# A change to a kernel

A Trainium2 kernel in raw Bass. Each change is traced through the code before it is run; then its result is given, and at the end why.

## The inputs

The reference program's inputs, by name, type and shape:

~~~text
r_user_features: int32 [512, 1]
r_candidate_features: int32 [512, 1]
r_recent_features: int32 [512, 50]
L0_rec_user_emb: float32 [12500, 128]
L0_rec_cand_emb: float32 [2500, 128]
L0_rec_recent_emb: float32 [50, 2500, 128]
L0_rec_gru_W_ih: float32 [384, 128]
L0_rec_gru_W_hh: float32 [384, 128]
L0_rec_gru_b_ih: float32 [384]
L0_rec_gru_b_hh: float32 [384]
L0_rec_att_W1: float32 [512, 32]
L0_rec_att_b1: float32 [32]
L0_rec_att_a1: float32 []
L0_rec_att_W2: float32 [32, 32]
L0_rec_att_b2: float32 [32]
L0_rec_att_a2: float32 []
L0_rec_att_W3: float32 [32, 1]
L0_rec_att_b3: float32 [1]
L0_rec_aug_Wr: float32 [256, 128]
L0_rec_aug_br: float32 [128]
L0_rec_aug_Wu: float32 [256, 128]
L0_rec_aug_bu: float32 [128]
L0_rec_aug_Wh: float32 [256, 128]
L0_rec_aug_bh: float32 [128]
L0_rec_dnn_W1: float32 [384, 128]
L0_rec_dnn_b1: float32 [128]
L0_rec_bn1_g: float32 [128]
L0_rec_bn1_b: float32 [128]
L0_rec_dnn_a1: float32 []
L0_rec_dnn_W2: float32 [128, 64]
L0_rec_dnn_b2: float32 [64]
L0_rec_bn2_g: float32 [64]
L0_rec_bn2_b: float32 [64]
L0_rec_dnn_a2: float32 []
L0_rec_dnn_W3: float32 [64, 1]
L0_rec_dnn_b3: float32 [1]
~~~

## The kernel

This version passes the check below. Parts that the changes do not touch are left out, as marked.

~~~python
import concourse.bass as bass
from concourse import mybir
from contextlib import ExitStack
B = 512
P = 128
NC = B // P
T = 50
CANDS = 2500
USERS = 12500
H2 = 64
A = 32
G = P // A
LAG = 5
FIRST = LAG + 1
RING = 8
AHEAD = 4
LOOPS = (T - FIRST - AHEAD) // RING
WHOLE = T - LAG
HALVES = (slice(0, B // 2), slice(B // 2, B))
EPS = 1e-5
(IH_R, IH_Z, IH_N, HH_R, HH_Z, HH_N, AUG_R, AUG_U, AUG_H, BN1_G, BN1_B, ATT_B1, ATT_B2,
 BN2_G, BN2_B, ATT_A1, ATT_A2, DNN_A1, DNN_A2, ATT_B3, DNN_B3, SMALL) = range(22)
(W_IR, W_IZ, W_IN, W_HR, W_HZ, W_HN, W_ARX, W_AUX, W_AHX, W_ARH, W_AUH, W_AHH,
 W_DU, W_DC, W_DH, WEIGHTS) = range(16)
SPLIT = W_ARH
INPUT = W_IN + 1
def recommender(nc, recent_idx, user_idx, cand_idx, user_emb, cand_emb, recent_emb,
# ... lines 28 to 31 left out
    ALU = mybir.AluOpType
    ACT = mybir.ActivationFunctionType
    with ExitStack() as ctx:
        def sb(name, shape, dt=fp32):
            return ctx.enter_context(nc.sbuf_tensor(name, shape, dt))
        def sem(name):
            return ctx.enter_context(nc.semaphore(name))
# ... lines 39 to 41 left out
        sm = sb("sm", [P, SMALL])
        bias_r = sb("bias_r", [P, 1])
        bias_z = sb("bias_z", [P, 1])
        att_nb2 = sb("att_nb2", [P, 1])
        att_na2 = sb("att_na2", [P, 1])
# ... lines 47 to 51 left out
        d2 = sb("d2", [P, H2])
        d3 = sb("d3", [H2, 1])
# ... lines 54 to 65 left out
        fix_rows = sb("fix_rows", [P, 2, NC, P])
        x_hi = sb("x_hi", [P, 2, B], fp32r)
        x_lo = sb("x_lo", [P, 2, B], fp32r)
        user_t = sb("user_t", [P, B])
        cand_t = sb("cand_t", [P, B])
        h = sb("h", [P, RING, B])
        h_hi = sb("h_hi", [P, RING, B], fp32r)
        h_lo = sb("h_lo", [P, RING, B], fp32r)
# ... lines 74 to 81 left out
        att_c = sb("att_c", [P, B])
        att_v1 = sb("att_v1", [P, B])
        att_n1 = sb("att_n1", [P, B])
        att_o1 = sb("att_o1", [P, B])
        att_p2 = sb("att_p2", [P, B])
        att_n2 = sb("att_n2", [P, B])
        att_o2 = sb("att_o2", [P, B])
        score = sb("score", [G, B])
        score_all = sb("score_all", [P, 2, G, B])
        score_dram = nc.dram_tensor("score_dram", [G, B], fp32, kind="Internal").ap()
        ah = sb("ah", [P, 2, B])
        ar = sb("ar", [P, B])
        au = sb("au", [P, B])
        su = sb("su", [P, B])
        rh = sb("rh", [P, B])
        hhat = sb("hhat", [P, B])
        keep = sb("keep", [P, B])
        take = sb("take", [P, B])
        dy = sb("dy", [P, B])
        dn = sb("dn", [P, B])
        dz1 = sb("dz1", [P, B])
        dz2 = sb("dz2", [H2, B])
        stats = sb("stats", [P, 6])
        aggr = sb("aggr", [P, 2])
        eps = sb("eps", [P, 1])
        pace = sb("pace", [P, 1])
        table_touch = sb("table_touch", [P, 1])
        std = sb("std", [P, 1])
        rstd = sb("rstd", [P, 1])
        gain = sb("gain", [P, 1])
        offset = sb("offset", [P, 1])
        ones = sb("ones", [1, B])
        bias_rows = sb("bias_rows", [1, P + H2])
        y = sb("y", [1, B])
        def bank(name):
            return ctx.enter_context(nc.psum_tensor(name, [P, B], fp32))
        ps_r, ps_z, ps_nx, ps_nh = bank("ps_r"), bank("ps_z"), bank("ps_nx"), bank("ps_nh")
        ps_x, ps_att, ps_au = bank("ps_x"), bank("ps_att"), bank("ps_au")
        ps_a = bank("ps_a")
        fix_idx_loaded, input_w_loaded, rest_w_loaded = map(
            sem, ("fix_idx_loaded", "input_w_loaded", "rest_w_loaded"))
        idx_loaded, small_loaded, w_loaded, att_loaded, dnn_loaded = map(
            sem, ("idx_loaded", "small_loaded", "w_loaded", "att_loaded", "dnn_loaded"))
# ... lines 125 to 127 left out
        fix_gathered = [sem("user_gathered"), sem("cand_gathered")]
# ... lines 129 to 132 left out
        fix_turned, fix_copied, cand_done, att_c_ready, att_w_ready = map(
            sem, ("fix_turned", "fix_copied", "cand_done", "att_c_ready", "att_w_ready"))
        x_turned, x_hi_ready, x_lo_ready = map(sem, ("x_turned", "x_hi_ready", "x_lo_ready"))
# ... lines 136 to 138 left out
        h_ready, h_hi_ready, h_lo_ready, hc_ready = map(sem, ("h_ready", "h_hi_ready", "h_lo_ready", "hc_ready"))
        att1_done, att2_done, att3_done = map(sem, ("att1_done", "att2_done", "att3_done"))
        v1_ready, n1_ready, o1_ready, p2_ready, n2_ready, o2_ready = map(
            sem, ("v1_ready", "n1_ready", "o1_ready", "p2_ready", "n2_ready", "o2_ready"))
        score_ready, score_stored = map(sem, ("score_ready", "score_stored"))
        spread = [sem(f"spread{j}") for j in range(G)]
        ar_done, au_done, ah_done = map(sem, ("ar_done", "au_done", "ah_done"))
        ar_ready, au_ready, hhat_ready = map(sem, ("ar_ready", "au_ready", "hhat_ready"))
        rh_ready, su_ready, keep_ready, take_ready, ah_ready, constants_set, dnn_made = map(
            sem, ("rh_ready", "su_ready", "keep_ready", "take_ready", "ah_ready", "constants_set", "dnn_made"))
        dnn1_done, dnn2_done, dnn3_done, dnn_step, var_ready, std_ready, y_ready, stored = map(
            sem, ("dnn1_done", "dnn2_done", "dnn3_done", "dnn_step", "var_ready", "std_ready", "y_ready", "stored"))
        def col(c, parts=P):
            return sm[0:parts, c:c + 1]
        def exists(i, k):
            return 0 <= RING * i + k < T if isinstance(i, int) else True
        def count(eng, semaphore, value):
            if not isinstance(value, int) or value > 0:
                eng.wait_ge(semaphore, value)
        def ends_group(i, k):
            return exists(i, k) and (k % G == G - 1 or (isinstance(i, int) and RING * i + k == T - 1))
        def scores_at_once(i, k):
            return ends_group(i, k - 1) and exists(i, k) and not opening(i, k)
        def scores_later(i, k):
            return ends_group(i, k - 2) and not scores_at_once(i, k - 1)
        def group(i, k):
            return (RING // G) * i + k // G
        def opening(i, k):
            return isinstance(i, int) and RING * i + k < LAG
        def pieces(gru):
            if gru:
                return ((slice(0, B), ps_a, ps_a),)
            return (HALVES[0], ps_a, ps_nh), (HALVES[1], ps_z, ps_nx)
        def aug_count(s, piece=1):
            if isinstance(s, int) and s >= WHOLE:
                return WHOLE + 2 * (s - WHOLE) + piece + 1
            return s + 1
        def run(eng, step):
            for k in range(FIRST):
                step(0, k)
            with eng.Fori(0, LOOPS) as i:
                for k in range(FIRST, FIRST + RING):
                    step(i, k)
            for k in range(FIRST, T + LAG - RING * LOOPS):
                step(LOOPS, k)
        block = ctx.enter_context(nc.Block())
        @block.sync
        def _(sp):
            sp.dma_start(idx_raw[:, 0:T, :], recent_idx).then_inc(idx_loaded, 16)
            sp.dma_start(fix_raw[:, 0, :], user_idx).then_inc(fix_idx_loaded, 16)
            sp.dma_start(fix_raw[:, 1, :], cand_idx).then_inc(fix_idx_loaded, 16)
            sp.dma_start(w[:, 0:INPUT, :], weights[:, 0:INPUT, :]).then_inc(input_w_loaded, 16)
            sp.dma_start(w[:, INPUT:SPLIT, :], weights[:, INPUT:SPLIT, :]).then_inc(w_loaded, 16)
            sp.dma_start(sm[:], small).then_inc(small_loaded, 16)
            sp.dma_start(w[:, SPLIT:WEIGHTS, :], weights[:, SPLIT:WEIGHTS, :]).then_inc(rest_w_loaded, 16)
            sp.dma_start(w1[:], att_w1).then_inc(att_loaded, 16)
            sp.dma_start(d2[:], dnn_w2).then_inc(dnn_loaded, 16)
            sp.dma_start(d3[:], dnn_w3).then_inc(dnn_loaded, 16)
            sp.dma_start(bias_rows[:], dnn_bias).then_inc(dnn_loaded, 16)
            sp.wait_ge(diag_cleared, 2)
            for j in range(G):
                block_j = slice(A * j, A * (j + 1))
                sp.dma_start(w2_diag[block_j, block_j], att_w2).then_inc(att_loaded, 16)
                sp.dma_start(w3_diag[block_j, j:j + 1], att_w3).then_inc(att_loaded, 16)
            for g in range(-(-T // G)):
                sp.wait_ge(score_ready, g + 1)
                for j in range(G):
                    count(sp, spread[j], 16 * g)
                sp.dma_start(score_dram, score[:]).then_inc(score_stored, 16)
                sp.wait_ge(score_stored, 16 * g + 16)
                count(sp, su_ready, G * g - G)
                for j in range(min(G, T - G * g)):
                    sp.dma_start(score_all[:, g % 2, j, :], score_dram[j:j + 1, :].broadcast_to([P, B]))\
                        .then_inc(spread[j], 16)
            sp.wait_ge(y_ready, 1)
            sp.dma_start(out, y[:]).then_inc(stored, 16)
            sp.wait_ge(stored, 16)
        @block.gpsimd
        def _(pool):
# ... lines 218 to 251 left out
            def step(i, k):
                t = RING * i + k
                if (k + 1) % AHEAD == 0 and exists(i, k + 1 + AHEAD):
                    place_indices(i, k + 1 + AHEAD)
                    pool.wait_ge(idx_copied, (RING // AHEAD) * i + (k + 1) // AHEAD + 2)
                if exists(i, k + AHEAD):
                    if not opening(i, k):
                        pool.wait_ge(h_ready, t)
                        count(pool, paced, t - LAG)
                        nc.gpsimd.tensor_tensor(pace[:], identity[:, 0:1], identity[:, 0:1], ALU.mult).then_inc(paced, 1)
                    elif k == AHEAD:
                        pool.wait_ge(h_ready, 1)
                    gather(i, k + AHEAD)
                if isinstance(i, int) and t == T - AHEAD:
                    gather_fixed(0, user_emb)
            run(pool, step)
        @block.scalar
        def _(act):
            def split_x(i, k):
                act.wait_ge(x_turned, RING * i + k + 1)
                nc.scalar.activation(x_hi[:, k % 2, :], ps_x[:], ACT.Copy).then_inc(x_hi_ready, 1)
            act.wait_ge(constants_set, 1)
            nc.scalar.activation(table_touch[:], eps[:], ACT.Sigmoid).then_inc(table_loaded, 1)
            act.wait_ge(table_loaded, 1)
            split_x(0, 0)
            act.wait_ge(small_loaded, 16)
            act.wait_ge(bias_ready, 4)
            def make_score(g):
                act.wait_ge(att3_done, g + 1)
                count(act, score_stored, 16 * g)
                nc.scalar.activation(score[:], ps_att[0:G, :], ACT.Sigmoid, bias=col(ATT_B3, G))\
                    .then_inc(score_ready, 1)
            def step(i, k):
                t = RING * i + k
                s = t - LAG
                gru, aug = exists(i, k), exists(i, k - LAG)
                if isinstance(i, int) and t == T:
                    act.wait_ge(fix_turned, 2)
                    nc.scalar.activation(user_t[:], ps_x[:], ACT.Copy).then_inc(fix_copied, 1)
                if gru:
                    act.wait_ge(r_done, t + 1)
                    nc.scalar.activation(r[:], ps_r[:], ACT.Sigmoid, bias=bias_r[:]).then_inc(r_ready, 1)
                if opening(i, k) and k == G - 1:
                    act.wait_ge(fix_turned, 1)
                    nc.scalar.activation(cand_t[:], ps_att[:], ACT.Copy).then_inc(fix_copied, 1)
                if scores_later(i, k):
# ... lines 298 to 305 left out
                if gru:
                    act.wait_ge(n_pre_ready, t + 1)
                    nc.scalar.activation(n[:], n_pre[:], ACT.Tanh, bias=col(IH_N)).then_inc(n_ready, 1)
                if opening(i, k) and k < LAG - 1:
                    split_x(i, k + 2)
                if aug:
                    for p, (cols, reset, _) in enumerate(pieces(gru)):
                        act.wait_ge(ar_done, aug_count(s, p))
                        nc.scalar.activation(ar[:, cols], reset[:, cols], ACT.Sigmoid, bias=col(AUG_R)).then_inc(ar_ready, 1)
                if aug:
                    act.wait_ge(au_done, s + 1)
                    nc.scalar.activation(au[:], ps_au[:], ACT.Sigmoid, bias=col(AUG_U)).then_inc(au_ready, 1)
                if gru:
                    act.wait_ge(h_ready, t + 1)
                    nc.scalar.activation(h_hi[:, k % RING, :], h[:, k % RING, :], ACT.Copy).then_inc(h_hi_ready, 1)
                if ends_group(i, k - 1):
                    act.wait_ge(att2_done, group(i, k - 1) + 1)
                    nc.scalar.activation(att_p2[:], ps_att[:], ACT.Relu, bias=col(ATT_B2)).then_inc(p2_ready, 1)
                    nc.scalar.activation(att_n2[:], ps_att[:], ACT.Relu, bias=att_nb2[:], scale=-1.0).then_inc(n2_ready, 1)
                if aug:
                    for p, (cols, _, candidate) in enumerate(pieces(gru)):
                        act.wait_ge(ah_done, aug_count(s, p))
                        nc.scalar.activation(hhat[:, cols], candidate[:, cols], ACT.Tanh, bias=col(AUG_H))\
                            .then_inc(hhat_ready, 1)
                if scores_at_once(i, k):
                    make_score(group(i, k - 1))
            run(act, step)
            for layer, parts in ((0, P), (1, H2)):
                act.wait_ge(var_ready, layer + 1)
                nc.scalar.activation(std[0:parts], aggr[0:parts, 1:2], ACT.Sqrt, bias=eps[0:parts]).then_inc(std_ready, 1)
        @block.vector
        def _(dve):
            nc.vector.memset(eps[:], EPS).then_inc(constants_set, 1)
            nc.vector.memset(idx_all[:], 0).then_inc(idx_step, 1)
            nc.vector.memset(h[:, RING - 1, :], 0.0).then_inc(gru_zeroed, 1)
# ... lines 341 to 371 left out
            def split_x(i, k):
                dve.wait_ge(x_hi_ready, RING * i + k + 1)
                nc.vector.tensor_tensor(x_lo[:, k % 2, :], ps_x[:], x_hi[:, k % 2, :].bitcast(fp32),
                                        ALU.subtract).then_inc(x_lo_ready, 1)
# ... lines 376 to 382 left out
            for j in range(G):
                last = nc.vector.tensor_tensor(w1_c[:, j, :], w1[:, 1, :], w1[:, 2, :], ALU.subtract)
            last.then_inc(att_w_ready, 1)
            split_x(0, 0)
            def product(i, k):
                dve.wait_ge(h_ready, RING * i + k + 1)
                nc.vector.tensor_tensor(hc[:, k % G, :], h[:, k % RING, :], cand_t[:], ALU.mult).then_inc(hc_ready, 1)
            def step(i, k):
                t = RING * i + k
                s = t - LAG
                gru, aug = exists(i, k), exists(i, k - LAG)
# ... lines 394 to 406 left out
                if gru:
# ... lines 408 to 413 left out
                    nc.vector.scalar_tensor_tensor(out=zn[:], in0=z[:], scalar=1.0, in1=n[:],
                                                   op0=ALU.subtract, op1=ALU.mult).then_inc(zn_ready, 1)
                if ends_group(i, k - 1):
                    g = group(i, k - 1)
                    dve.wait_ge(att1_done, g + 1)
                    if isinstance(i, int) and g == 0:
                        dve.wait_ge(att_c_ready, 1)
                    nc.vector.tensor_tensor(att_v1[:], ps_att[:], att_c[:], ALU.add).then_inc(v1_ready, 1)
                if aug:
                    old = ah[:, (k - LAG - 1) % 2, :]
                    for p, (cols, _, _) in enumerate(pieces(gru)):
                        dve.wait_ge(ar_ready, aug_count(s, p))
                        count(dve, ah_ready, aug_count(s - 1))
                        nc.vector.tensor_tensor(rh[:, cols], ar[:, cols], old[:, cols], ALU.mult).then_inc(rh_ready, 1)
                if ends_group(i, k - 1):
                    dve.wait_ge(v1_ready, g + 1)
                    nc.vector.tensor_scalar(att_n1[:], att_v1[:], 0.0, col(ATT_A1), ALU.min, ALU.mult).then_inc(n1_ready, 1)
                    dve.wait_ge(n1_ready, g + 1)
                    nc.vector.scalar_tensor_tensor(out=att_o1[:], in0=att_v1[:], scalar=0.0, in1=att_n1[:],
                                                   op0=ALU.max, op1=ALU.add).then_inc(o1_ready, 1)
                if gru:
                    dve.wait_ge(zh_ready, t + 1)
                    dve.wait_ge(zn_ready, t + 1)
                    nc.vector.tensor_tensor(h[:, slot, :], zh[:], zn[:], ALU.subtract).then_inc(h_ready, 1)
                if opening(i, k) and k < LAG - 1:
                    split_x(i, k + 2)
                if gru:
                    dve.wait_ge(h_ready, t + 1)
                    dve.wait_ge(h_hi_ready, t + 1)
                    nc.vector.tensor_tensor(h_lo[:, slot, :], h[:, slot, :], h_hi[:, slot, :].bitcast(fp32),
                                            ALU.subtract).then_inc(h_lo_ready, 1)
                if opening(i, k) and k == G - 1:
                    product(i, 1)
                    dve.wait_ge(cand_done, 1)
                    nc.vector.tensor_scalar(att_c[:], ps_au[:], col(ATT_B1), None, ALU.add).then_inc(att_c_ready, 1)
                    product(i, 2)
                if ends_group(i, k - 1):
                    dve.wait_ge(p2_ready, g + 1)
                    dve.wait_ge(n2_ready, g + 1)
                    nc.vector.scalar_tensor_tensor(out=att_o2[:], in0=att_n2[:], scalar=att_na2[:], in1=att_p2[:],
                                                   op0=ALU.mult, op1=ALU.add).then_inc(o2_ready, 1)
                if aug:
                    new = ah[:, (k - LAG) % 2, :]
                    dve.wait_ge(spread[(k - LAG) % G], 16 * group(i, k - LAG) + 16)
                    dve.wait_ge(au_ready, s + 1)
                    nc.vector.tensor_tensor(su[:], au[:], score_all[:, ((k - LAG) // G) % 2, (k - LAG) % G, :],
                                            ALU.mult).then_inc(su_ready, 1)
                    for p, (cols, _, _) in enumerate(pieces(gru)):
                        dve.wait_ge(su_ready, s + 1)
                        nc.vector.scalar_tensor_tensor(out=keep[:, cols], in0=su[:, cols], scalar=1.0, in1=old[:, cols],
                                                       op0=ALU.subtract, op1=ALU.mult).then_inc(keep_ready, 1)
                    for p, (cols, _, _) in enumerate(pieces(gru)):
                        dve.wait_ge(hhat_ready, aug_count(s, p))
                        nc.vector.tensor_tensor(take[:, cols], su[:, cols], hhat[:, cols], ALU.mult).then_inc(take_ready, 1)
                    for p, (cols, _, _) in enumerate(pieces(gru)):
                        dve.wait_ge(keep_ready, aug_count(s, p))
                        dve.wait_ge(take_ready, aug_count(s, p))
                        nc.vector.tensor_tensor(new[:, cols], take[:, cols], keep[:, cols], ALU.subtract).then_inc(ah_ready, 1)
                if gru and not (opening(i, k) and k < G - 1):
                    if k % G == 0:
                        dve.wait_ge(att1_done, group(i, k))
                    product(i, k)
            run(dve, step)
            done = 0
            def link(ins):
                nonlocal done
                done += 1
                ins.then_inc(dnn_step, 1)
                dve.wait_ge(dnn_step, done)
            for layer, (parts, ps, ready, g_, b_, a, dst) in enumerate((
                    (P, ps_r, dnn1_done, BN1_G, BN1_B, DNN_A1, dz1),
                    (H2, ps_att, dnn2_done, BN2_G, BN2_B, DNN_A2, dz2))):
                on = slice(0, parts)
                dve.wait_ge(ready, 1)
                link(nc.vector.bn_stats(stats[on], ps[on]))
                nc.vector.bn_aggr(aggr[on], stats[on]).then_inc(var_ready, 1)
                dve.wait_ge(std_ready, layer + 1)
                link(nc.vector.reciprocal(rstd[on], std[on]))
                link(nc.vector.tensor_tensor(gain[on], rstd[on], col(g_, parts), ALU.mult))
                link(nc.vector.scalar_tensor_tensor(out=offset[on], in0=aggr[on, 0:1], scalar=gain[on],
                                                    in1=col(b_, parts), op0=ALU.mult, op1=ALU.subtract))
                for cols in HALVES:
                    link(nc.vector.tensor_scalar(dy[on, cols], ps[on, cols], gain[on], offset[on], ALU.mult, ALU.subtract))
                    link(nc.vector.tensor_scalar(dn[on, cols], dy[on, cols], 0.0, col(a, parts), ALU.min, ALU.mult))
                    nc.vector.scalar_tensor_tensor(out=dst[on, cols], in0=dy[on, cols], scalar=0.0, in1=dn[on, cols],
                                                   op0=ALU.max, op1=ALU.add).then_inc(dnn_made, 1)
            dve.wait_ge(dnn3_done, 1)
            nc.vector.tensor_scalar(y[:], ps_x[0:1, :], col(DNN_B3, 1), None, ALU.add).then_inc(y_ready, 1)
        @block.tensor
        def _(pe):
            mm = nc.tensor.matmul
            def turn(src, ps, semaphore):
                for c in range(NC):
                    last = nc.tensor.transpose(ps[:, c * P:(c + 1) * P], src[:, c, :], identity[:])
                last.then_inc(semaphore, 1)
# ... lines 509 to 511 left out
            def exact(ps, block_, hi, lo, start, stop, cols=slice(0, B)):
                mm(ps[:, cols], w_hi[:, block_, :], hi[:, cols], start=start, stop=False)
                mm(ps[:, cols], w_lo[:, block_, :], hi[:, cols], start=False, stop=False)
                return mm(ps[:, cols], w_hi[:, block_, :], lo[:, cols], start=False, stop=stop)
# ... lines 516 to 548 left out
            def attention_3(i, k):
                pe.wait_ge(o2_ready, group(i, k) + 1)
                mm(ps_att[0:G, :], w3_diag[:], att_o2[:], start=True, stop=True).then_inc(att3_done, 1)
# ... lines 552 to 575 left out
            def steady_step(i, k):
# ... lines 577 to 609 left out
                pe.wait_ge(rh_ready, s + 1)
                mm(ps_a[:], w[:, W_AHH, :], rh[:], start=False, stop=True).then_inc(ah_done, 1)
                if exists(i, k + 2):
                    pe.wait_ge(x_lo_ready, t + 2)
                    turn_x(i, k + 2)
                if scores_at_once(i, k):
                    attention_3(i, k - 1)
            def closing_step(i, k):
                t = RING * i + k
                s = t - LAG
                halves = pieces(False)
                old = ah[:, (k - LAG - 1) % 2, :]
                state_hi, state_lo = h_hi[:, (k - LAG) % RING, :], h_lo[:, (k - LAG) % RING, :]
                if t == T:
                    pe.wait_ge(fix_gathered[0], 16 * NC)
                    turn(fix_rows[:, 0], ps_x, fix_turned)
                if t == T + 1:
                    pe.wait_ge(fix_copied, 2)
                    pe.wait_ge(dnn_loaded, 48)
                    pe.wait_ge(constants_set, 2)
                    mm(ps_r[:], bias_rows[:, 0:P], ones[:], start=True, stop=False)
                    mm(ps_r[:], w[:, W_DU, :], user_t[:], start=False, stop=False)
                    mm(ps_r[:], w[:, W_DC, :], cand_t[:], start=False, stop=False)
                pe.wait_ge(au_ready, s)
                exact(ps_au, W_AUX, state_hi, state_lo, True, False)
                if scores_later(i, k):
                    attention_3(i, k - 2)
                pe.wait_ge(hhat_ready, WHOLE)
                pe.wait_ge(ar_ready, aug_count(s - 1))
                for cols, reset, _ in halves:
                    exact(reset, W_ARX, state_hi, state_lo, True, False, cols)
                if ends_group(i, k - 1):
                    attention_1(i, k - 1)
                for p, (cols, reset, _) in enumerate(halves):
                    pe.wait_ge(ah_ready, aug_count(s - 1, p))
                    mm(reset[:, cols], w[:, W_ARH, :], old[:, cols], start=False, stop=True).then_inc(ar_done, 1)
                    last = mm(ps_au[:, cols], w[:, W_AUH, :], old[:, cols], start=False, stop=p == 1)
                last.then_inc(au_done, 1)
                pe.wait_ge(hhat_ready, aug_count(s - 1))
                for cols, _, candidate in halves:
                    exact(candidate, W_AHX, state_hi, state_lo, True, False, cols)
                for p, (cols, _, candidate) in enumerate(halves):
                    pe.wait_ge(rh_ready, aug_count(s, p))
                    mm(candidate[:, cols], w[:, W_AHH, :], rh[:, cols], start=False, stop=True).then_inc(ah_done, 1)
                if ends_group(i, k - 1):
                    attention_2(i, k - 1)
            def step(i, k):
                if opening(i, k):
                    opening_step(i, k)
                elif exists(i, k):
                    steady_step(i, k)
                else:
                    closing_step(i, k)
            run(pe, step)
            pe.wait_ge(score_ready, -(-T // G))
            mm(ps_att[0:H2, :], bias_rows[:, P:P + H2], ones[:], start=True, stop=False)
            for p, cols in enumerate(HALVES):
                pe.wait_ge(ah_ready, aug_count(T - 1, p))
                last = mm(ps_r[:, cols], w[:, W_DH, :], ah[:, (T - 1) % 2, cols], start=False, stop=p == 1)
            last.then_inc(dnn1_done, 1)
            for p, cols in enumerate(HALVES):
                pe.wait_ge(dnn_made, p + 1)
                last = mm(ps_att[0:H2, cols], d2[:], dz1[:, cols], start=False, stop=p == 1)
            last.then_inc(dnn2_done, 1)
            for p, cols in enumerate(HALVES):
                pe.wait_ge(dnn_made, p + 3)
                last = mm(ps_x[0:1, cols], d3[:], dz2[:, cols], start=True, stop=True)
            last.then_inc(dnn3_done, 1)
def kernel(**inputs):
    import numpy as np
    import concourse.bacc as bacc
    from concourse.bass_utils import run_bass_kernel_spmd
    x = {name.replace("L0_rec_", ""): np.asarray(a) for name, a in inputs.items()}
    def rows_of(a, n):
        return a.reshape(n, P, a.shape[1]).transpose(1, 0, 2)
# ... lines 685 to 696 left out
    for c, a in ((IH_R, x["gru_b_ih"][0:P]), (IH_Z, x["gru_b_ih"][P:2 * P]), (IH_N, x["gru_b_ih"][2 * P:]),
# ... lines 698 to 700 left out
                 (ATT_B1, np.tile(x["att_b1"], G)), (ATT_B2, np.tile(x["att_b2"], G)),
# ... lines 702 to 724 left out
    aps = {name: nc.dram_tensor(name, a.shape, mybir.dt.from_np(a.dtype), kind="ExternalInput").ap()
           for name, a in arrays.items()}
    out = nc.dram_tensor("out", (1, B), mybir.dt.float32, kind="ExternalOutput").ap()
# ... lines 728 to 731 left out
~~~

## The check

Each version is built for the chip and then run in the instruction-level simulator with its race detector on. The run must end, and the outputs must be finite and agree with the reference within bounds. A version can fail by a data race, a semaphore race, a deadlock, NaN or inf, wrong values, a read of memory that it has not written, or a refusal by the build. The simulator fills memory that was never written with NaN and refuses most reads of bytes that still belong to an earlier tile. The race detector takes semaphore waits and drains, with what follows from them, as order. Queue order serves between TensorE's matmuls and transposes, except in the row-tile case below; on another engine it does not order a compute instruction's write after an earlier compute instruction's read, whatever the distance. It also counts as data races, when nothing orders them, two engines on one PSUM bank and 32-partition quadrant, reads included; two matmuls from different row tiles of one tiling mode into one bank and quadrant; and two Pool instructions in which different Q7 cores both read or both write the same 16 partitions, the cores being counted from each operand's start partition. A wait on an engine's compute instruction covers its earlier compute instructions. Most reads of SBUF or PSUM bytes last written under another tensor's name are refused, padding included.

## Change 1, to the kernel above

~~~diff
--- before.py
+++ after.py
@@ -97,10 +97,11 @@
         hhat = sb("hhat", [P, B])
         keep = sb("keep", [P, B])
         take = sb("take", [P, B])
-        dy = sb("dy", [P, B])
-        dn = sb("dn", [P, B])
-        dz1 = sb("dz1", [P, B])
-        dz2 = sb("dz2", [H2, B])
+        dnn_p = sb("dnn_p", [P, B])
+        dnn_n = sb("dnn_n", [P, B])
+        d2_n = sb("d2_n", [P, H2])
+        d3_n = sb("d3_n", [H2, 1])
+        dnn_na = sb("dnn_na", [P, 2])
         stats = sb("stats", [P, 6])
         aggr = sb("aggr", [P, 2])
         eps = sb("eps", [P, 1])
@@ -110,6 +111,8 @@
         rstd = sb("rstd", [P, 1])
         gain = sb("gain", [P, 1])
         offset = sb("offset", [P, 1])
+        minus = sb("minus", [P, 1])
+        shift = sb("shift", [P, 1])
         ones = sb("ones", [1, B])
         bias_rows = sb("bias_rows", [1, P + H2])
         y = sb("y", [1, B])
@@ -144,6 +147,7 @@
         spread = [sem(f"spread{j}") for j in range(G)]
         ar_done, au_done, ah_done = map(sem, ("ar_done", "au_done", "ah_done"))
         ar_ready, au_ready, hhat_ready = map(sem, ("ar_ready", "au_ready", "hhat_ready"))
+        norm_ready, d_n_ready, dnn_na_ready = map(sem, ("norm_ready", "d_n_ready", "dnn_na_ready"))
         rh_ready, su_ready, keep_ready, take_ready, ah_ready, constants_set, dnn_made = map(
             sem, ("rh_ready", "su_ready", "keep_ready", "take_ready", "ah_ready", "constants_set", "dnn_made"))
         dnn1_done, dnn2_done, dnn3_done, dnn_step, var_ready, std_ready, y_ready, stored = map(
@@ -165,22 +169,19 @@
             return (RING // G) * i + k // G
         def opening(i, k):
             return isinstance(i, int) and RING * i + k < LAG
-        def pieces(gru):
-            if gru:
-                return ((slice(0, B), ps_a, ps_a),)
-            return (HALVES[0], ps_a, ps_nh), (HALVES[1], ps_z, ps_nx)
+        reset_of, update_of, candidate_of = (ps_a, ps_z), (ps_au, ps_x), (ps_nh, ps_nx)
         def aug_count(s, piece=1):
             if isinstance(s, int) and s >= WHOLE:
                 return WHOLE + 2 * (s - WHOLE) + piece + 1
             return s + 1
-        def run(eng, step):
+        def run(eng, step, closing_step):
             for k in range(FIRST):
                 step(0, k)
             with eng.Fori(0, LOOPS) as i:
                 for k in range(FIRST, FIRST + RING):
                     step(i, k)
             for k in range(FIRST, T + LAG - RING * LOOPS):
-                step(LOOPS, k)
+                (step if exists(LOOPS, k) else closing_step)(LOOPS, k)
         block = ctx.enter_context(nc.Block())
         @block.sync
         def _(sp):
@@ -264,7 +265,7 @@
                     gather(i, k + AHEAD)
                 if isinstance(i, int) and t == T - AHEAD:
                     gather_fixed(0, user_emb)
-            run(pool, step)
+            run(pool, step, lambda i, k: None)
         @block.scalar
         def _(act):
             def split_x(i, k):
@@ -276,6 +277,10 @@
             split_x(0, 0)
             act.wait_ge(small_loaded, 16)
             act.wait_ge(bias_ready, 4)
+            def hidden_2(g):
+                act.wait_ge(att2_done, g + 1)
+                nc.scalar.activation(att_p2[:], ps_att[:], ACT.Relu, bias=col(ATT_B2)).then_inc(p2_ready, 1)
+                nc.scalar.activation(att_n2[:], ps_att[:], ACT.Relu, bias=att_nb2[:], scale=-1.0).then_inc(n2_ready, 1)
             def make_score(g):
                 act.wait_ge(att3_done, g + 1)
                 count(act, score_stored, 16 * g)
@@ -285,7 +290,7 @@
                 t = RING * i + k
                 s = t - LAG
                 gru, aug = exists(i, k), exists(i, k - LAG)
-                if isinstance(i, int) and t == T:
+                if isinstance(i, int) and t == T - 1:
                     act.wait_ge(fix_turned, 2)
                     nc.scalar.activation(user_t[:], ps_x[:], ACT.Copy).then_inc(fix_copied, 1)
                 if gru:
@@ -309,30 +314,53 @@
                 if opening(i, k) and k < LAG - 1:
                     split_x(i, k + 2)
                 if aug:
-                    for p, (cols, reset, _) in enumerate(pieces(gru)):
-                        act.wait_ge(ar_done, aug_count(s, p))
-                        nc.scalar.activation(ar[:, cols], reset[:, cols], ACT.Sigmoid, bias=col(AUG_R)).then_inc(ar_ready, 1)
-                if aug:
+                    act.wait_ge(ar_done, s + 1)
+                    nc.scalar.activation(ar[:], ps_a[:], ACT.Sigmoid, bias=col(AUG_R)).then_inc(ar_ready, 1)
                     act.wait_ge(au_done, s + 1)
                     nc.scalar.activation(au[:], ps_au[:], ACT.Sigmoid, bias=col(AUG_U)).then_inc(au_ready, 1)
                 if gru:
                     act.wait_ge(h_ready, t + 1)
                     nc.scalar.activation(h_hi[:, k % RING, :], h[:, k % RING, :], ACT.Copy).then_inc(h_hi_ready, 1)
                 if ends_group(i, k - 1):
-                    act.wait_ge(att2_done, group(i, k - 1) + 1)
-                    nc.scalar.activation(att_p2[:], ps_att[:], ACT.Relu, bias=col(ATT_B2)).then_inc(p2_ready, 1)
-                    nc.scalar.activation(att_n2[:], ps_att[:], ACT.Relu, bias=att_nb2[:], scale=-1.0).then_inc(n2_ready, 1)
+                    hidden_2(group(i, k - 1))
                 if aug:
-                    for p, (cols, _, candidate) in enumerate(pieces(gru)):
-                        act.wait_ge(ah_done, aug_count(s, p))
-                        nc.scalar.activation(hhat[:, cols], candidate[:, cols], ACT.Tanh, bias=col(AUG_H))\
-                            .then_inc(hhat_ready, 1)
+                    act.wait_ge(ah_done, s + 1)
+                    nc.scalar.activation(hhat[:], ps_a[:], ACT.Tanh, bias=col(AUG_H)).then_inc(hhat_ready, 1)
                 if scores_at_once(i, k):
                     make_score(group(i, k - 1))
-            run(act, step)
-            for layer, parts in ((0, P), (1, H2)):
+            def closing_gate(dst, bank, done, ready, s, p, bias):
+                cols = HALVES[p]
+                act.wait_ge(done, aug_count(s, p))
+                nc.scalar.activation(dst[:, cols], bank[p][:, cols], ACT.Sigmoid, bias=bias).then_inc(ready, 1)
+            def closing_candidate(s, p):
+                cols = HALVES[p]
+                act.wait_ge(ah_done, aug_count(s, p))
+                nc.scalar.activation(hhat[:, cols], candidate_of[p][:, cols], ACT.Tanh, bias=col(AUG_H))\
+                    .then_inc(hhat_ready, 1)
+            def closing_step(i, k):
+                t = RING * i + k
+                s = t - LAG
+                if t > T:
+                    closing_candidate(s - 1, 1)
+                closing_gate(ar, reset_of, ar_done, ar_ready, s, 0, col(AUG_R))
+                closing_gate(au, update_of, au_done, au_ready, s, 0, col(AUG_U))
+                if scores_later(i, k):
+                    make_score(group(i, k - 2))
+                closing_candidate(s, 0)
+                closing_gate(ar, reset_of, ar_done, ar_ready, s, 1, col(AUG_R))
+                if ends_group(i, k - 1):
+                    hidden_2(group(i, k - 1))
+                closing_gate(au, update_of, au_done, au_ready, s, 1, col(AUG_U))
+                if s == T - 1:
+                    closing_candidate(s, 1)
+            run(act, step, closing_step)
+            for layer, (parts, ps) in enumerate(((P, ps_r), (H2, ps_att))):
+                on = slice(0, parts)
                 act.wait_ge(var_ready, layer + 1)
-                nc.scalar.activation(std[0:parts], aggr[0:parts, 1:2], ACT.Sqrt, bias=eps[0:parts]).then_inc(std_ready, 1)
+                nc.scalar.activation(std[on], aggr[on, 1:2], ACT.Sqrt, bias=eps[on]).then_inc(std_ready, 1)
+                act.wait_ge(norm_ready, layer + 1)
+                nc.scalar.activation(dnn_p[on], ps[on], ACT.Relu, bias=shift[on], scale=gain[on]).then_inc(dnn_made, 1)
+                nc.scalar.activation(dnn_n[on], ps[on], ACT.Relu, bias=offset[on], scale=minus[on]).then_inc(dnn_made, 1)
         @block.vector
         def _(dve):
             nc.vector.memset(eps[:], EPS).then_inc(constants_set, 1)
@@ -387,6 +415,20 @@
             def product(i, k):
                 dve.wait_ge(h_ready, RING * i + k + 1)
                 nc.vector.tensor_tensor(hc[:, k % G, :], h[:, k % RING, :], cand_t[:], ALU.mult).then_inc(hc_ready, 1)
+            def hidden_1_sum(g):
+                dve.wait_ge(att1_done, g + 1)
+                nc.vector.tensor_tensor(att_v1[:], ps_att[:], att_c[:], ALU.add).then_inc(v1_ready, 1)
+            def hidden_1(g):
+                dve.wait_ge(v1_ready, g + 1)
+                nc.vector.tensor_scalar(att_n1[:], att_v1[:], 0.0, col(ATT_A1), ALU.min, ALU.mult).then_inc(n1_ready, 1)
+                dve.wait_ge(n1_ready, g + 1)
+                nc.vector.scalar_tensor_tensor(out=att_o1[:], in0=att_v1[:], scalar=0.0, in1=att_n1[:],
+                                               op0=ALU.max, op1=ALU.add).then_inc(o1_ready, 1)
+            def hidden_2(g):
+                dve.wait_ge(p2_ready, g + 1)
+                dve.wait_ge(n2_ready, g + 1)
+                nc.vector.scalar_tensor_tensor(out=att_o2[:], in0=att_n2[:], scalar=att_na2[:], in1=att_p2[:],
+                                               op0=ALU.mult, op1=ALU.add).then_inc(o2_ready, 1)
             def step(i, k):
                 t = RING * i + k
                 s = t - LAG
@@ -415,22 +457,16 @@
                                                    op0=ALU.subtract, op1=ALU.mult).then_inc(zn_ready, 1)
                 if ends_group(i, k - 1):
                     g = group(i, k - 1)
-                    dve.wait_ge(att1_done, g + 1)
                     if isinstance(i, int) and g == 0:
                         dve.wait_ge(att_c_ready, 1)
-                    nc.vector.tensor_tensor(att_v1[:], ps_att[:], att_c[:], ALU.add).then_inc(v1_ready, 1)
+                    hidden_1_sum(g)
                 if aug:
                     old = ah[:, (k - LAG - 1) % 2, :]
-                    for p, (cols, _, _) in enumerate(pieces(gru)):
-                        dve.wait_ge(ar_ready, aug_count(s, p))
-                        count(dve, ah_ready, aug_count(s - 1))
-                        nc.vector.tensor_tensor(rh[:, cols], ar[:, cols], old[:, cols], ALU.mult).then_inc(rh_ready, 1)
-                if ends_group(i, k - 1):
-                    dve.wait_ge(v1_ready, g + 1)
-                    nc.vector.tensor_scalar(att_n1[:], att_v1[:], 0.0, col(ATT_A1), ALU.min, ALU.mult).then_inc(n1_ready, 1)
-                    dve.wait_ge(n1_ready, g + 1)
-                    nc.vector.scalar_tensor_tensor(out=att_o1[:], in0=att_v1[:], scalar=0.0, in1=att_n1[:],
-                                                   op0=ALU.max, op1=ALU.add).then_inc(o1_ready, 1)
+                    dve.wait_ge(ar_ready, s + 1)
+                    count(dve, ah_ready, s)
+                    nc.vector.tensor_tensor(rh[:], ar[:], old, ALU.mult).then_inc(rh_ready, 1)
+                if ends_group(i, k - 1):
+                    hidden_1(g)
                 if gru:
                     dve.wait_ge(zh_ready, t + 1)
                     dve.wait_ge(zn_ready, t + 1)
@@ -448,41 +484,90 @@
                     nc.vector.tensor_scalar(att_c[:], ps_au[:], col(ATT_B1), None, ALU.add).then_inc(att_c_ready, 1)
                     product(i, 2)
                 if ends_group(i, k - 1):
-                    dve.wait_ge(p2_ready, g + 1)
-                    dve.wait_ge(n2_ready, g + 1)
-                    nc.vector.scalar_tensor_tensor(out=att_o2[:], in0=att_n2[:], scalar=att_na2[:], in1=att_p2[:],
-                                                   op0=ALU.mult, op1=ALU.add).then_inc(o2_ready, 1)
+                    hidden_2(g)
+                last = isinstance(i, int) and t == T - 1
+                if last:
+                    product(i, k)
                 if aug:
                     new = ah[:, (k - LAG) % 2, :]
                     dve.wait_ge(spread[(k - LAG) % G], 16 * group(i, k - LAG) + 16)
                     dve.wait_ge(au_ready, s + 1)
                     nc.vector.tensor_tensor(su[:], au[:], score_all[:, ((k - LAG) // G) % 2, (k - LAG) % G, :],
                                             ALU.mult).then_inc(su_ready, 1)
-                    for p, (cols, _, _) in enumerate(pieces(gru)):
-                        dve.wait_ge(su_ready, s + 1)
-                        nc.vector.scalar_tensor_tensor(out=keep[:, cols], in0=su[:, cols], scalar=1.0, in1=old[:, cols],
-                                                       op0=ALU.subtract, op1=ALU.mult).then_inc(keep_ready, 1)
-                    for p, (cols, _, _) in enumerate(pieces(gru)):
-                        dve.wait_ge(hhat_ready, aug_count(s, p))
-                        nc.vector.tensor_tensor(take[:, cols], su[:, cols], hhat[:, cols], ALU.mult).then_inc(take_ready, 1)
-                    for p, (cols, _, _) in enumerate(pieces(gru)):
-                        dve.wait_ge(keep_ready, aug_count(s, p))
-                        dve.wait_ge(take_ready, aug_count(s, p))
-                        nc.vector.tensor_tensor(new[:, cols], take[:, cols], keep[:, cols], ALU.subtract).then_inc(ah_ready, 1)
-                if gru and not (opening(i, k) and k < G - 1):
+                    dve.wait_ge(su_ready, s + 1)
+                    nc.vector.scalar_tensor_tensor(out=keep[:], in0=su[:], scalar=1.0, in1=old,
+                                                   op0=ALU.subtract, op1=ALU.mult).then_inc(keep_ready, 1)
+                    dve.wait_ge(hhat_ready, s + 1)
+                    nc.vector.tensor_tensor(take[:], su[:], hhat[:], ALU.mult).then_inc(take_ready, 1)
+                    dve.wait_ge(keep_ready, s + 1)
+                    dve.wait_ge(take_ready, s + 1)
+                    nc.vector.tensor_tensor(new, take[:], keep[:], ALU.subtract).then_inc(ah_ready, 1)
+                if not last and not (opening(i, k) and k < G - 1):
                     if k % G == 0:
                         dve.wait_ge(att1_done, group(i, k))
                     product(i, k)
-            run(dve, step)
+            def negative_weights():
+                dve.wait_ge(dnn_loaded, 48)
+                nc.vector.tensor_scalar(dnn_na[:], sm[:, DNN_A1:DNN_A2 + 1], -1.0, None, ALU.mult).then_inc(dnn_na_ready, 1)
+                dve.wait_ge(dnn_na_ready, 1)
+                nc.vector.tensor_scalar(d2_n[:], d2[:], dnn_na[:, 0:1], None, ALU.mult).then_inc(d_n_ready, 1)
+                nc.vector.tensor_scalar(d3_n[:], d3[:], dnn_na[0:H2, 1:2], None, ALU.mult).then_inc(d_n_ready, 1)
+            def closing_reset(s, p):
+                cols = HALVES[p]
+                dve.wait_ge(ar_ready, aug_count(s, p))
+                dve.wait_ge(ah_ready, aug_count(s - 1, p))
+                nc.vector.tensor_tensor(rh[:, cols], ar[:, cols], ah[:, (s - 1) % 2, cols], ALU.mult).then_inc(rh_ready, 1)
+            def closing_keep(s, p):
+                cols = HALVES[p]
+                dve.wait_ge(spread[s % G], 16 * (s // G) + 16)
+                dve.wait_ge(au_ready, aug_count(s, p))
+                nc.vector.tensor_tensor(su[:, cols], au[:, cols], score_all[:, (s // G) % 2, s % G, cols],
+                                        ALU.mult).then_inc(su_ready, 1)
+                dve.wait_ge(su_ready, aug_count(s, p))
+                nc.vector.scalar_tensor_tensor(out=keep[:, cols], in0=su[:, cols], scalar=1.0, in1=ah[:, (s - 1) % 2, cols],
+                                               op0=ALU.subtract, op1=ALU.mult).then_inc(keep_ready, 1)
+            def closing_take(s, p):
+                cols = HALVES[p]
+                dve.wait_ge(hhat_ready, aug_count(s, p))
+                nc.vector.tensor_tensor(take[:, cols], su[:, cols], hhat[:, cols], ALU.mult).then_inc(take_ready, 1)
+            def closing_state(s, p):
+                cols = HALVES[p]
+                dve.wait_ge(keep_ready, aug_count(s, p))
+                dve.wait_ge(take_ready, aug_count(s, p))
+                nc.vector.tensor_tensor(ah[:, s % 2, cols], take[:, cols], keep[:, cols], ALU.subtract).then_inc(ah_ready, 1)
+            def closing_step(i, k):
+                t = RING * i + k
+                s = t - LAG
+                if t > T:
+                    closing_take(s - 1, 1)
+                else:
+                    negative_weights()
+                if ends_group(i, k - 1):
+                    hidden_1_sum(group(i, k - 1))
+                closing_reset(s, 0)
+                if t > T:
+                    closing_state(s - 1, 1)
+                if ends_group(i, k - 1):
+                    hidden_1(group(i, k - 1))
+                closing_keep(s, 0)
+                closing_take(s, 0)
+                closing_reset(s, 1)
+                closing_state(s, 0)
+                if ends_group(i, k - 1):
+                    hidden_2(group(i, k - 1))
+                closing_keep(s, 1)
+                if s == T - 1:
+                    closing_take(s, 1)
+                    closing_state(s, 1)
+            run(dve, step, closing_step)
             done = 0
             def link(ins):
                 nonlocal done
                 done += 1
                 ins.then_inc(dnn_step, 1)
                 dve.wait_ge(dnn_step, done)
-            for layer, (parts, ps, ready, g_, b_, a, dst) in enumerate((
-                    (P, ps_r, dnn1_done, BN1_G, BN1_B, DNN_A1, dz1),
-                    (H2, ps_att, dnn2_done, BN2_G, BN2_B, DNN_A2, dz2))):
+            for layer, (parts, ps, ready, g_, b_) in enumerate((
+                    (P, ps_r, dnn1_done, BN1_G, BN1_B), (H2, ps_att, dnn2_done, BN2_G, BN2_B))):
                 on = slice(0, parts)
                 dve.wait_ge(ready, 1)
                 link(nc.vector.bn_stats(stats[on], ps[on]))
@@ -490,13 +575,10 @@
                 dve.wait_ge(std_ready, layer + 1)
                 link(nc.vector.reciprocal(rstd[on], std[on]))
                 link(nc.vector.tensor_tensor(gain[on], rstd[on], col(g_, parts), ALU.mult))
+                nc.vector.tensor_scalar(minus[on], gain[on], -1.0, None, ALU.mult)
                 link(nc.vector.scalar_tensor_tensor(out=offset[on], in0=aggr[on, 0:1], scalar=gain[on],
                                                     in1=col(b_, parts), op0=ALU.mult, op1=ALU.subtract))
-                for cols in HALVES:
-                    link(nc.vector.tensor_scalar(dy[on, cols], ps[on, cols], gain[on], offset[on], ALU.mult, ALU.subtract))
-                    link(nc.vector.tensor_scalar(dn[on, cols], dy[on, cols], 0.0, col(a, parts), ALU.min, ALU.mult))
-                    nc.vector.scalar_tensor_tensor(out=dst[on, cols], in0=dy[on, cols], scalar=0.0, in1=dn[on, cols],
-                                                   op0=ALU.max, op1=ALU.add).then_inc(dnn_made, 1)
+                nc.vector.tensor_scalar(shift[on], offset[on], -1.0, None, ALU.mult).then_inc(norm_ready, 1)
             dve.wait_ge(dnn3_done, 1)
             nc.vector.tensor_scalar(y[:], ps_x[0:1, :], col(DNN_B3, 1), None, ALU.add).then_inc(y_ready, 1)
         @block.tensor
@@ -614,67 +696,76 @@
                     turn_x(i, k + 2)
                 if scores_at_once(i, k):
                     attention_3(i, k - 1)
+                if isinstance(i, int) and t == T - 2:
+                    pe.wait_ge(fix_gathered[0], 16 * NC)
+                    pe.wait_ge(x_lo_ready, T)
+                    turn(fix_rows[:, 0], ps_x, fix_turned)
+            def closing_inputs(s, p):
+                cols = HALVES[p]
+                state_hi, state_lo = h_hi[:, s % RING, :], h_lo[:, s % RING, :]
+                pe.wait_ge(au_ready, aug_count(s - 1, p))
+                exact(update_of[p], W_AUX, state_hi, state_lo, True, False, cols)
+                pe.wait_ge(ar_ready, aug_count(s - 1, p))
+                exact(reset_of[p], W_ARX, state_hi, state_lo, True, False, cols)
+                pe.wait_ge(hhat_ready, aug_count(s - 1, p))
+                exact(candidate_of[p], W_AHX, state_hi, state_lo, True, False, cols)
+            def closing_gates(s, p):
+                cols = HALVES[p]
+                old = ah[:, (s - 1) % 2, cols]
+                pe.wait_ge(ah_ready, aug_count(s - 1, p))
+                mm(reset_of[p][:, cols], w[:, W_ARH, :], old, start=False, stop=True).then_inc(ar_done, 1)
+                mm(update_of[p][:, cols], w[:, W_AUH, :], old, start=False, stop=True).then_inc(au_done, 1)
+            def closing_candidate(s, p):
+                cols = HALVES[p]
+                pe.wait_ge(rh_ready, aug_count(s, p))
+                mm(candidate_of[p][:, cols], w[:, W_AHH, :], rh[:, cols], start=False, stop=True).then_inc(ah_done, 1)
             def closing_step(i, k):
                 t = RING * i + k
                 s = t - LAG
-                halves = pieces(False)
-                old = ah[:, (k - LAG - 1) % 2, :]
-                state_hi, state_lo = h_hi[:, (k - LAG) % RING, :], h_lo[:, (k - LAG) % RING, :]
                 if t == T:
-                    pe.wait_ge(fix_gathered[0], 16 * NC)
-                    turn(fix_rows[:, 0], ps_x, fix_turned)
-                if t == T + 1:
                     pe.wait_ge(fix_copied, 2)
-                    pe.wait_ge(dnn_loaded, 48)
-                    pe.wait_ge(constants_set, 2)
-                    mm(ps_r[:], bias_rows[:, 0:P], ones[:], start=True, stop=False)
-                    mm(ps_r[:], w[:, W_DU, :], user_t[:], start=False, stop=False)
-                    mm(ps_r[:], w[:, W_DC, :], cand_t[:], start=False, stop=False)
-                pe.wait_ge(au_ready, s)
-                exact(ps_au, W_AUX, state_hi, state_lo, True, False)
-                if scores_later(i, k):
-                    attention_3(i, k - 2)
-                pe.wait_ge(hhat_ready, WHOLE)
-                pe.wait_ge(ar_ready, aug_count(s - 1))
-                for cols, reset, _ in halves:
-                    exact(reset, W_ARX, state_hi, state_lo, True, False, cols)
-                if ends_group(i, k - 1):
+                    pe.wait_ge(h_ready, T)
+                    pe.wait_ge(h_lo_ready, T)
+                    pe.wait_ge(hhat_ready, WHOLE)
+                    closing_inputs(s, 0)
                     attention_1(i, k - 1)
-                for p, (cols, reset, _) in enumerate(halves):
-                    pe.wait_ge(ah_ready, aug_count(s - 1, p))
-                    mm(reset[:, cols], w[:, W_ARH, :], old[:, cols], start=False, stop=True).then_inc(ar_done, 1)
-                    last = mm(ps_au[:, cols], w[:, W_AUH, :], old[:, cols], start=False, stop=p == 1)
-                last.then_inc(au_done, 1)
-                pe.wait_ge(hhat_ready, aug_count(s - 1))
-                for cols, _, candidate in halves:
-                    exact(candidate, W_AHX, state_hi, state_lo, True, False, cols)
-                for p, (cols, _, candidate) in enumerate(halves):
-                    pe.wait_ge(rh_ready, aug_count(s, p))
-                    mm(candidate[:, cols], w[:, W_AHH, :], rh[:, cols], start=False, stop=True).then_inc(ah_done, 1)
+                closing_gates(s, 0)
+                closing_inputs(s, 1)
+                closing_candidate(s, 0)
                 if ends_group(i, k - 1):
                     attention_2(i, k - 1)
+                closing_gates(s, 1)
+                if s + 1 < T:
+                    closing_inputs(s + 1, 0)
+                closing_candidate(s, 1)
+                if ends_group(i, k - 1):
+                    attention_3(i, k - 1)
             def step(i, k):
                 if opening(i, k):
                     opening_step(i, k)
-                elif exists(i, k):
+                else:
                     steady_step(i, k)
-                else:
-                    closing_step(i, k)
-            run(pe, step)
-            pe.wait_ge(score_ready, -(-T // G))
-            mm(ps_att[0:H2, :], bias_rows[:, P:P + H2], ones[:], start=True, stop=False)
+            run(pe, step, closing_step)
+            pe.wait_ge(dnn_loaded, 48)
+            pe.wait_ge(constants_set, 2)
+            mm(ps_r[:], w[:, W_DC, :], cand_t[:], start=True, stop=False)
+            mm(ps_r[:], w[:, W_DU, :], user_t[:], start=False, stop=False)
+            mm(ps_r[:], bias_rows[:, 0:P], ones[:], start=False, stop=False)
             for p, cols in enumerate(HALVES):
                 pe.wait_ge(ah_ready, aug_count(T - 1, p))
                 last = mm(ps_r[:, cols], w[:, W_DH, :], ah[:, (T - 1) % 2, cols], start=False, stop=p == 1)
             last.then_inc(dnn1_done, 1)
-            for p, cols in enumerate(HALVES):
-                pe.wait_ge(dnn_made, p + 1)
-                last = mm(ps_att[0:H2, cols], d2[:], dz1[:, cols], start=False, stop=p == 1)
-            last.then_inc(dnn2_done, 1)
-            for p, cols in enumerate(HALVES):
-                pe.wait_ge(dnn_made, p + 3)
-                last = mm(ps_x[0:1, cols], d3[:], dz2[:, cols], start=True, stop=True)
-            last.then_inc(dnn3_done, 1)
+            pe.wait_ge(score_ready, -(-T // G))
+            mm(ps_att[0:H2, :], bias_rows[:, P:P + H2], ones[:], start=True, stop=False)
+            pe.wait_ge(d_n_ready, 2)
+            pe.wait_ge(dnn_made, 1)
+            mm(ps_att[0:H2, :], d2[:], dnn_p[:], start=False, stop=False)
+            pe.wait_ge(dnn_made, 2)
+            mm(ps_att[0:H2, :], d2_n[:], dnn_n[:], start=False, stop=True).then_inc(dnn2_done, 1)
+            pe.wait_ge(dnn_made, 3)
+            mm(ps_x[0:1, :], d3[:], dnn_p[0:H2, :], start=True, stop=False)
+            pe.wait_ge(dnn_made, 4)
+            mm(ps_x[0:1, :], d3_n[:], dnn_n[0:H2, :], start=False, stop=True).then_inc(dnn3_done, 1)
 def kernel(**inputs):
     import numpy as np
     import concourse.bacc as bacc
~~~

### Trace

**Step 1. The diff in order.**
- Buffers: `dy, dn, dz1, dz2` go; `dnn_p, dnn_n, d2_n, d3_n, dnn_na, minus, shift` come.
- Semaphores `norm_ready`, `d_n_ready`, `dnn_na_ready` are added.
- `pieces` becomes `reset_of=(ps_a,ps_z)`, `update_of=(ps_au,ps_x)`, `candidate_of=(ps_nh,ps_nx)`; `run` takes a `closing_step`.
- Pool: empty closing steps.
- ACT: `user_t` copy moves from t=50 to t=49; steady gates stay whole-width; new half-wise closing steps; the DNN activations read `ps_r` and `ps_att`.
- DVE: helpers; `product` moves earlier at t=49; new closing steps, `negative_weights`, `minus`, `shift`.
- PE: user transpose moves to the end of t=48; new closing order; the DNN start moves after the loop, with signed pairs of matmuls.

**Step 2. Trips and counts.** LOOPS=(50-6-4)//8=5. The loop covers t=6..45, then `step` runs t=46..49 and `closing_step` t=50..54, s=45..49. WHOLE=45. `aug_count` gives 45 for s=44, 46/47 for s=45, 48/49 for s=46, and 54/55 for s=49. Pool did nothing at t≥50 before, since `exists(i, k + 1 + AHEAD)`, `exists(i, k + AHEAD)` and `t == T - AHEAD` are false there, so its lambda loses nothing. Dropping `gru` from the product condition is neutral because `step` now sees only existing t.

**Step 3. Does the moved user transpose hit live `ps_x`, or hang?** PE at t=48 waits `x_lo_ready, T`, which is 50: x 49, the last one, has been split by DVE, which waited for ACT's `x_hi_ready`. Both reads of `ps_x` are covered. ACT stops at the start of t=49 on `fix_turned, 2`; a hang would need the split of x 49 to lie in ACT's step 49. The steady split lines are left out. The steady wait `x_lo_ready, t + 2` at step t asks for x t+1, the same distance. Its turn comes at the end of step t-1, and step t waits on its split, which points to ACT's step t. `gather_fixed(0)` is issued by Pool at t=46; its body is left out. No printed line shows a cycle.

**Step 4. First closing trip, PE banks.** `fix_copied, 2` frees `ps_x`. `h_ready, T` covers the t=49 reads: ACT's `ps_z` read precedes Tanh, which `zn` needs, and DVE's reads precede `h_ready`. `hhat_ready, 45` and `ar_ready, 45` free `ps_a`; `au_ready, 45` frees `ps_au`. `h_lo_ready, 50` covers `h_hi` too, through DVE's wait. States 45..49 use ring slots 5,6,7,0,1, all still resident. Half 0 and half 1 never share a bank, so no `start=True` clears the bits of another open group; the Trainium skill's PSUM page states that such a clear covers the whole bank in the written quadrants.

**Step 5. Can the t=50 waits form a cycle?** PE: inputs(45,0), attention 1 of group 12, gates(45,0), inputs(45,1), candidate on `rh_ready` 46, attention 2, gates(45,1) on `ah_ready` 45, inputs(46,0) on counts 46, candidate on 47, attention 3. DVE makes the group sum, `rh` 46, `o1`, keep 46, take 46, `rh` 47, state 46, `o2`, keep 47. ACT makes ar 46, au 46, hhat 46, ar 47, the relu pair, au 47. Each need is made earlier: attention 2 needs `o1_ready`, which DVE issues right after `rh` 46, before its `hhat_ready` wait. Attention 3 needs `o2_ready` 13, behind ACT's `p2/n2` and state 46. No cycle appears. Attention 1 and 2 bodies are left out.

**Step 6. Middle and last trips.** At t=51 ACT starts with hhat 47, which PE's inputs(46,1) needs. DVE takes 47, makes `rh` 48, then state 47, which gates(46,1) needs. `make_score(12)` waits `att3_done` 13, already queued at the end of PE's t=50. At s=48 DVE needs `spread[0]` = 16*12+16=208. SP sends it after `score_ready` 13 and `su_ready` 4*12-4=44, so the half-wise `su` counts disturb nothing. At t=54 both engines finish half 1 in the `s == T - 1` branches; `ah_ready` reaches 55.

**Step 7. Do writes after reads have waits?** `su` half p is read by keep and take; `closing_state(s-1,p)` waits both. `keep` and `take` are read by the state; `closing_reset` waits `ah_ready` for s-1. Half 1 of `take` is rewritten at the start of the next step; its previous reader, state(s-2,1), was waited for in closing_reset(s-1,1). `rh` half p: PE's read ends before `ah_done`, then hhat, then the take that precedes the reset. `ah[:, s%2]` half p: `keep_ready` of s-1 covers the DVE reads, and `au_ready` of s-1 covers PE's gates. ACT overwrites `ar` and `au` after gates that waited `ah_ready` s-1, later than their DVE reads; `hhat` is rewritten after `rh_ready` of s, later than take s-1. All close through named waits, not queue order.

**Step 8. The t=49 product.** It writes `hc` slot 1. At t=48, k=8 gives `att1_done` ≥ 12, so group 11's reads ended. The reads of `h` wait on `h_ready` 50.

**Step 9. New weights.** `DNN_A1`, `DNN_A2` are columns 17 and 18, so `dnn_na` is [P,2]. The RAW is closed by `dnn_na_ready`; `d2` and `d3` by `dnn_loaded` 48, three DMAs of 16. PE waits `d_n_ready, 2`. Operands start at partition 0 and are fp32 in SBUF.

**Step 10. DNN values.** offset = mean*gain - b; shift is its negation. `dnn_p` = relu(gain*x + b - mean*gain) = relu(y). `dnn_n` = relu(-gain*x + offset) = relu(-y). Then d2·p + (-a·d2)·n is W·(max(y,0)+a·min(y,0)), with `a` on d2's input rows. Signs agree.

**Step 11. Is `minus` visible to ACT and safe in layer 2?** It carries no increment, but `norm_ready` on the later `shift` covers it; its input `gain` was linked, and `offset` is linked before `shift`. In layer 2 DVE waits `dnn2_done`, behind `dnn_made` 2, behind both ACT reads of gain, shift, offset and minus. `stats` and `aggr` are freed by `std_ready` and the linked offset. ACT rewrites `dnn_p` after `var_ready` 2, behind both matmuls. PE's third and fourth waits are `dnn_made` 3 and 4.

**Step 12. Banks at the end.** `ps_r` was last read at t=49, before `h_ready` 50. `ps_att` is free after `score_ready` 13. `ps_x` half 1 was read by ACT's au 55, which state 55 follows, and PE waits `ah_ready` 55. ACT reads `ps_r` or `ps_att` only after DVE's bn_stats completed, so no two engines meet in a bank.

**Step 13. Space.** The four removed buffers take 8192 bytes per partition; the new ones take under 4.5 KiB.

**Step 14. Weighing.** No fault follows from the printed lines. The riskiest new access is the user transpose into `ps_x` at t=48, closed by `pe.wait_ge(x_lo_ready, T)`, with its next overwrite closed by `pe.wait_ge(fix_copied, 2)`. The remaining doubt lies in the unprinted split and attention lines. The forecast is a pass.

Verdict before the run: it passes the check (chance of passing: 85 in 100).

### Result

The version passed the check. It also gave the right result on a Trainium2 chip.

## Why change 1 passed

A near version failed with a data race:

~~~text
PsumBankConflict: PSUM bank conflict (core 0): PE WRITE(ps_a) and the earlier Activation READ(ps_a) both use PSUM bank 7, partitions 0-31, and nothing orders them: the earlier instruction is Activation instruction #424 and engine PE is only synchronized with Activation instructions through #423.
Prior Instruction I-916 : ACT Activation wait:S[ah_done]>=45 out=[dt.float32@hhat_set:[[512, 128], [1, 512]]] in=[dt.float32@ps_a_set:[[512, 128], [1, 512]], dt.float32@sm_set+8:[[21, 128], [1, 1]], 1, 0] func=ActivationFunctionType.Tanh  update:S[hhat_ready]++1
[cut]
~~~

From that version to this one:

~~~diff
--- before.py
+++ after.py
@@ -727,4 +727,5 @@
                     pe.wait_ge(h_ready, T)
                     pe.wait_ge(h_lo_ready, T)
+                    pe.wait_ge(hhat_ready, WHOLE)
                     closing_inputs(s, 0)
                     attention_1(i, k - 1)
~~~

The tight place is the first closing trip, t=50. The last steady read of `ps_a` is ACT's `nc.scalar.activation(hhat[:], ps_a[:], ACT.Tanh, ...)` for s=44, at the end of ACT's t=49. `closing_inputs(45, 0)` then writes `ps_a` as `reset_of[0]`, after `au_ready` 45 and `ar_ready` 45. Both counts come from activations issued before that Tanh. The helper's own `hhat_ready` wait follows the reset matmuls, so it is too late for `ps_a`. `h_lo_ready, T` reaches only as far as the `h_hi` activation, likely #423, since no group ends there and nothing stands between it and the Tanh. `pe.wait_ge(hhat_ready, WHOLE)`, value 45, before the call orders the read.

The near version lacks exactly this line. Its message names PE's write of `ps_a` against ACT #424, the Tanh waiting `ah_done>=45`, with PE synchronized only through #423. The rule comes from the message and from the Trainium skill's PSUM page: two engines must not touch one bank and quadrant at once, reads included. From s=45 the Tanh reads `ps_nh` and `ps_nx`, so later trips do not need the line. The other hand-overs hold through the waits recounted in the trace.

The trace in hindsight. The forecast was right. Step 4 decided it: "`hhat_ready, 45` and `ar_ready, 45` free `ps_a`" names the wait that the near version lacks. Step 14 ranks the user transpose into `ps_x` as riskiest; the near run shows that the `ps_a` hand-over had one closing line too.

Recounted and right: 46/47 up to 54/55, 208, 44, columns 17 and 18, 8192 bytes removed and 4372 added. Step 3 inferred where ACT splits x 49 from the wait distance, its lines being left out; step 5 left the bodies of `attention_1` and `attention_2` open. The pass settles both doubts for this check: no cycle and no race arose there.

To carry over. When a PSUM bank changes role between a steady loop and its tail, find the last steady read of that bank by the other engine and check that a wait covering that very instruction stands before the tail's first write. A helper's wait placed after that write does not count.
